# Two-layer equivariant graph network with windowed aggregation of edge messages

A Trainium2 kernel in Tile, and a series of changes to it. Each change is traced through the code, then its result is given.

The prologue multiplies the node features by the first layer's weights, stores `table[0]`, and computes `flag`, which tells whether the edges fit the planned windows. If they do, `windows` runs twice in units of four edge tiles: rows are gathered by indirect DMA, edge weights come from two matmuls, VectorE forms the products, and one-hot matmuls sum each group into PSUM before `turn` adds the sums to `sm` and `sr`. Between the aggregations `prepare` and `proceed` run the steps of node blocks, `second_nodes` in the first pass and `last_nodes` in the second, those of `proceed` once `READY` says a block's edges are summed. Otherwise the `Else` branch scatters edge messages into `acc` with accumulating DMAs and then runs the same node steps block by block. Tiles share slots by tag, the framework sets the semaphores, and in the windowed branch the matmuls issued through the `matmul` and `transpose` helpers are kept in program order.

## The inputs

The reference program's inputs, by name, type and shape:

~~~text
x: float32 [6250, 160]
src: int32 [200000]
dst: int32 [200000]
edge_attr_10: float32 [200000, 10]
edge_attr_4: float32 [200000, 4]
edge_attr_64: float32 [200000, 64]
node_vec1: float32 [6250, 1]
node_vec1_n2: float32 [6250, 1]
node_vec1_n3: float32 [6250, 1]
L0_gnn_Ws_sc_a: float32 [64, 64]
L0_gnn_Wv_sc_a: float32 [32, 32]
L0_gnn_Ws_sc_c: float32 [64, 64]
L0_gnn_Wv_sc_c: float32 [32, 32]
L0_gnn_Ws_l1_a: float32 [64, 64]
L0_gnn_Wv_l1_a: float32 [32, 32]
L0_gnn_Ws_l1_c: float32 [64, 64]
L0_gnn_Wv_l1_c: float32 [32, 32]
L0_gnn_W_fc1: float32 [10, 100]
L0_gnn_W_fc2: float32 [100, 192]
L0_gnn_Ws_l2_a: float32 [96, 96]
L0_gnn_Wv_l2_a: float32 [96, 96]
L0_gnn_Ws_l2_c: float32 [96, 96]
L0_gnn_Wv_l2_c: float32 [96, 96]
L0_gnn_Ws_l3: float32 [96, 64]
L0_gnn_Wv_l3: float32 [96, 32]
L1_gnn_lin1_ws: float32 [64, 64]
L1_gnn_lin1_wv: float32 [32, 32]
L1_gnn_fc_w1: float32 [64, 64]
L1_gnn_fc_w2: float32 [64, 224]
L1_gnn_sc_ws: float32 [64, 96]
L1_gnn_sc_wv: float32 [32, 32]
L1_gnn_lin2_ws: float32 [96, 96]
L1_gnn_lin2_wv: float32 [128, 32]
~~~

## The kernel

This version passes the check below.

~~~python
import math
from contextlib import ExitStack
import concourse.bass as bass
import concourse.tile as tile
from concourse import mybir
from concourse.masks import make_identity
from concourse._compat import with_exitstack
F32 = mybir.dt.float32
I32 = mybir.dt.int32
AF = mybir.ActivationFunctionType
OP = mybir.AluOpType
AX = mybir.AxisListType
ET = mybir.EngineType
P = 128
N = 6250
E = 200000
S, V = 64, 32
D = S + 3 * V
NB = (N + P - 1) // P
NT = (E + P - 1) // P
W = 32
TMIN, TMAX = 3, 12
NP = NB * P + W
CH = 48
EC = 8
BG = 4
ZERO = 8
ROWS = P * NB + P
EPS = 1e-5
C_S = math.sin(math.pi / 8.0)
C_X = math.cos(math.pi / 8.0)
def plan():
    groups, t = [], 0
    while t < NT:
        n = TMAX
        while n > TMIN:
            u = (t + n) / NT
            if 8 * n * u + u * math.sqrt(P * n) / 4 <= W - 1.4:
                break
            n -= 1
        n = min(n, NT - t)
        groups.append((t, n))
        t += n
    return groups
GROUPS = plan()
NG = len(GROUPS)
def ready():
    after = []
    for b in range(NB - 1):
        u = math.sqrt(P * (b + 1) / N)
        e = E * u + 4.5 * math.sqrt(E * u * (1 - u)) + 64
        after.append(next((g for g, (t, _) in enumerate(GROUPS) if t * P >= e), NG))
    return after + [NG]
READY = ready()
def zeroed(g):
    b = ZERO + 4 + (GROUPS[g][0] + GROUPS[g][1] - 1) // 4
    return NP if b >= NB else b * P
def rows_of(b):
    return min(P, N - b * P)
def edges_of(t):
    return min(P, E - t * P)
@with_exitstack
def kernel_body(ctx: ExitStack, tc: tile.TileContext, a, out):
    nc = tc.nc
    const = ctx.enter_context(tc.tile_pool(name="const", bufs=1))
    prologue = ExitStack()
    pre = prologue.enter_context(tc.tile_pool(name="pre", bufs=1))
    work = prologue.enter_context(tc.tile_pool(name="first", bufs=2))
    psum = ctx.enter_context(tc.tile_pool(name="psum", bufs=2, space=bass.MemoryType.PSUM))
    dram = ctx.enter_context(tc.tile_pool(name="dram", bufs=1, space=bass.MemoryType.DRAM))
    pair = [psum.tile([P, 512], F32, name=f"pair{k}", bufs=1) for k in range(2)]
    tail_n, tail_e = N - (NB - 1) * P, E - (NT - 1) * P
    table = [dram.tile([N, D], F32, name=f"table{i}") for i in range(2)]
    xmid = dram.tile([N, D], F32, name="xmid")
    xself = dram.tile([N, 192], F32, name="xself")
    SLOTS = (448, 640)
    acc = [dram.tile([ROWS, SLOTS[i]], F32, name=f"acc{i}") for i in range(2)]
    sm = const.tile([P, 4, NP], F32, name="sm")
    sr = const.tile([P, NP], F32, name="sr")
    def zero(b):
        c = slice(b * P, b * P + P if b < NB - 1 else NP)
        nc.vector.memset(sm[:, :, c], 0.0)
        nc.vector.memset(sr[:, c], 0.0)
    pinned = [True]
    def matmul(*args, **kw):
        r = nc.tensor.matmul(*args, **kw)
        if pinned[0]:
            tc.keep_in_program_order(r)
    def transpose(*args):
        r = nc.tensor.transpose(*args)
        if pinned[0]:
            tc.keep_in_program_order(r)
    chunks = [range(b, min(b + BG, NB - 1)) for b in range(0, NB - 1, BG)] + [range(NB - 1, NB)]
    xs = []
    for bs in chunks:
        x = work.tile([P, BG, D], F32, name="xg", bufs=len(chunks))
        if bs[0] < NB - 1:
            nc.sync.dma_start(x, a["x_main"][:, bs[0]:bs[-1] + 1, :])
        else:
            nc.sync.dma_start(x[:tail_n, 0, :], a["x_tail"])
        xs.append(x)
    first = (const.tile([P, CH, 1], I32, name="src0"), const.tile([P, CH, 4], F32, name="ea0"))
    nc.sync.dma_start(first[0], a["src_main"][:, :CH, :])
    nc.sync.dma_start(first[1], a["ea_main"][:, :CH, :])
    def spread(t, s, v, n, q):
        nc.vector.memset(t, 0.0)
        q.dma_start(t[0:S, 0:n], a[s])
        for k in range(2):
            q.dma_start(t[S + k * V:S + k * V + V, n + k * V:n + k * V + V], a[v])
    l1 = pre.tile([P, 2, P], F32, name="l1")
    l1z = pre.tile([P, 2, V], F32, name="l1z")
    spread(l1[:, 0], "Ws_l1_a", "Wv_l1_a", S, nc.scalar)
    spread(l1[:, 1], "Ws_l1_c", "Wv_l1_c", S, nc.scalar)
    ident = const.tile([P, P], F32, name="ident")
    make_identity(nc, ident)
    for j, (k, q) in enumerate((("a", nc.scalar), ("c", nc.gpsimd))):
        for r in range(0, P, V):
            q.dma_start(l1z[r:r + V, j, :], a[f"Wv_l1_{k}"])
    nv = const.tile([P, NB, 3], F32, name="nv")
    nc.gpsimd.dma_start(nv[:, :NB - 1, :], a["nv_main"])
    nc.gpsimd.dma_start(nv[:tail_n, NB - 1, :], a["nv_tail"])
    fold = const.tile([P, W], F32, name="fold")
    nc.vector.tensor_reduce(fold, ident.rearrange("p (c w) -> p w c", w=W), AX.X, OP.add)
    rest = [const.tile([P, P], F32, name=f"rest{k}") for k in range(3)]
    for t in rest:
        nc.vector.memset(t, 0.0)
    iota = const.tile([P, W], F32, name="iota")
    nc.gpsimd.iota(iota, pattern=[[1, W]], base=0, channel_multiplier=0,
                   allow_small_or_imprecise_dtypes=True)
    d = a["dst"]
    base = const.tile([1, NG], I32, name="base")
    segments, g0 = [], 0
    while g0 < NG:
        g1 = g0
        while g1 < NG and GROUPS[g1][1] == GROUPS[g0][1]:
            g1 += 1
        segments.append((g0, g1))
        g0 = g1
    for g0, g1 in segments:
        t0, n = GROUPS[g0]
        nc.gpsimd.dma_start(base[:, g0:g1], bass.AP(tensor=d.tensor, offset=d.offset + t0 * P,
                                                    ap=[[0, 1], [n * P, g1 - g0]]))
    raw = pre.tile([P, NT], I32, name="raw")
    nc.gpsimd.memset(raw[:, NT - 1:], 0)
    nc.gpsimd.dma_start(raw[:, :NT - 1], a["dst_main"][:, :, 0])
    nc.gpsimd.dma_start(raw[:tail_e, NT - 1:], a["dst_tail"])
    fc1 = [const.tile([P, 100], F32, name="fc1_0"), const.tile([P, P], F32, name="fc1_1")]
    for t in fc1:
        nc.gpsimd.memset(t, 0.0)
    nc.gpsimd.dma_start(fc1[0][0:10], a["W_fc1"])
    fc2 = [const.tile([100, 192], F32, name="fc2_0"), const.tile([P, 224], F32, name="fc2_1")]
    for c0, at, n in ((64, 0, 64), (0, 64, 64), (128, 128, 64)):
        nc.gpsimd.dma_start(fc2[0][:, at:at + n], a["W_fc2"][:, c0:c0 + n])
    w23 = pre.tile([96, 480], F32, name="w23")
    at = 0
    for k, n in (("Ws_l2_a_t", 96), ("Ws_l2_c_t", 96), ("Ws_l3", S),
                 ("Wv_l2_a_t", 96), ("Wv_l2_c_t", 96), ("Wv_l3", V)):
        nc.gpsimd.dma_start(w23[:, at:at + n], a[k])
        at += n
    rm0 = const.tile([96, 4, 2, S + V], F32, name="rm0")
    rr0 = const.tile([64, 2, 2 * V], F32, name="rr0")
    rm1 = const.tile([P, 4, 192], F32, name="rm1")
    rr1 = const.tile([P, 192], F32, name="rr1")
    for t in (rm0, rr0, rm1, rr1):
        nc.gpsimd.memset(t, 0.0)
    limits = pre.tile([1, 2, NG], F32, name="limits")
    nc.gpsimd.memset(limits[:, 0], 0.0)
    for b, g in enumerate(READY):
        if g < NG:
            nc.gpsimd.memset(limits[:, 0, g:min(READY[b + 1], NG)], float(P * (b + 1)))
    g0 = 0
    while g0 < NG:
        g1 = g0
        while g1 < NG and zeroed(g1) == zeroed(g0):
            g1 += 1
        nc.gpsimd.memset(limits[:, 1, g0:g1], float(zeroed(g0) - W))
        g0 = g1
    eps = const.tile([P, 1], F32, name="eps")
    nc.gpsimd.memset(eps, EPS)
    def turn_nodes(bs, x):
        m, n = len(bs), rows_of(bs[0])
        p = psum.tile([P, 512], F32, name="pw", bufs=3)
        for j in range(m):
            transpose(p[:, j * P:j * P + n], x[:n, j, 0:P], ident[:n, :n])
        last = work.tile([P, BG * V], F32, name="xz")
        nc.vector.tensor_copy(last[:n, :m * V].rearrange("p (j d) -> p j d", d=V), x[:n, 0:m, P:D])
        z = pair[0][:, 0:P]
        transpose(z[:m * V, :n], last[:n, :m * V], ident[:n, :n])
        xt = work.tile([P, BG * P], F32, name="xt", bufs=2)
        zt = work.tile([P, P], F32, name="zt", bufs=2)
        w = (m - 1) * P + n
        if (bs[0] // BG) % 2:
            nc.scalar.activation(xt[:, :w], p[:, :w], AF.Copy)
        else:
            nc.vector.tensor_copy(xt[:, :w], p[:, :w])
        nc.scalar.activation(zt[:m * V, :n], z[:m * V, :n], AF.Copy)
        return xt, zt
    def send_nodes(bs, xt, zt):
        n = rows_of(bs[0])
        rows = work.tile([P, BG, D], F32, name="rg", bufs=2)
        qs = []
        for j in range(len(bs)):
            tag, k = (("pg", 2), ("pn", 1), ("pg", 2), (None, 0))[j]
            p = psum.tile([P, 512], F32, name=tag, bufs=k) if tag else pair[1]
            q = p[:n, :2 * D].rearrange("p (w d) -> p w d", w=2)
            matmul(q[:, :, 0:P], xt[:, j * P:j * P + n], l1, start=True, stop=True)
            qs.append(q)
        for j, q in enumerate(qs):
            v = slice(j * V, j * V + V)
            matmul(q[:, :, P:D], zt[v, :n], l1z[v], start=True, stop=True,
                   tile_position=(j * V, 0))
        for j, (b, q) in enumerate(zip(bs, qs)):
            t = rows[:n, j, :]
            nc.scalar.activation(t, q[:, 0, :], AF.Copy, scale=nv[:n, b, 0:1])
            nc.vector.scalar_tensor_tensor(t, q[:, 1, :], nv[:n, b, 1:2], t,
                                           op0=OP.mult, op1=OP.add)
        if n == P:
            nc.sync.dma_start(
                table[0][bs[0] * P:(bs[-1] + 1) * P, :].rearrange("(j p) d -> p j d", p=P),
                rows[:, :len(bs), :])
        else:
            nc.sync.dma_start(table[0][bs[0] * P:N, :], rows[:n, 0, :])
    ones = pre.tile([1, P], F32, name="ones")
    nc.vector.memset(ones, 1.0)
    off = const.tile([P, NT], F32, name="off")
    flag = const.tile([1, 1], I32, name="flag")
    over = pre.tile([P, 1], F32, name="over")
    tops = pre.tile([1, 2], F32, name="tops")
    def check():
        basef = pre.tile([1, NG], F32, name="basef")
        nc.vector.tensor_copy(basef, base)
        nc.vector.tensor_copy(off, raw)
        p = psum.tile([P, 512], F32, name="pw", bufs=3)
        matmul(p[:, :NG], ones, basef, start=True, stop=True)
        for g0, g1 in segments:
            t0, n = GROUPS[g0]
            m = g1 - g0
            o = off[:, t0:t0 + m * n].rearrange("p (g t) -> p g t", t=n)
            nc.vector.tensor_tensor(o, o, p[:, g0:g1, None].to_broadcast([P, m, n]), OP.subtract)
        nc.vector.memset(off[tail_e:, NT - 1:], 0.0)
        ends = pre.tile([P, 2], F32, name="ends")
        nc.vector.tensor_reduce(ends[:, 0:1], off, AX.X, OP.max)
        nc.vector.tensor_reduce(ends[:, 1:2], off, AX.X, OP.min)
        nc.vector.tensor_scalar(ends[:, 0:1], ends[:, 0:1], float(W - 1), None, op0=OP.subtract)
        nc.vector.scalar_tensor_tensor(over, ends[:, 1:2], -1.0, ends[:, 0:1],
                                       op0=OP.mult, op1=OP.max)
        nc.vector.tensor_tensor(limits[:, 0], limits[:, 0], basef, OP.subtract)
        nc.vector.tensor_tensor(limits[:, 1], basef, limits[:, 1], OP.subtract)
        nc.vector.tensor_reduce(tops[:, 1:2], limits, AX.XY, OP.max)
    def checked():
        p = pair[0]
        transpose(p[:1, :P], over, ident)
        nc.vector.tensor_reduce(tops[:, 0:1], p[:1, :P], AX.X, OP.max)
        top = pre.tile([1, 1], F32, name="top")
        nc.vector.tensor_reduce(top, tops, AX.X, OP.max)
        nc.vector.tensor_scalar(flag, top, 0.0, None, op0=OP.is_le)
    previous = None
    for c, (bs, x) in enumerate(zip(chunks, xs)):
        now = bs, turn_nodes(bs, x)
        if previous:
            send_nodes(previous[0], *previous[1])
        previous = now
        if c == 5:
            check()
    send_nodes(previous[0], *previous[1])
    checked()
    r2, r3 = 1.0 / math.sqrt(2.0), 1.0 / math.sqrt(3.0)
    nc.vector.tensor_scalar(fc2[0][:, 160:], fc2[0][:, 160:], r3, None, op0=OP.mult)
    for b in range(ZERO):
        zero(b)
    wsc = [const.tile([P, 2, P], F32, name="wsc"), const.tile([V, 2, V], F32, name="wscz")]
    for j, k in enumerate("ac"):
        spread(wsc[0][:, j], f"Ws_sc_{k}", f"Wv_sc_{k}", S, nc.sync)
        nc.sync.dma_start(wsc[1][:, j], a[f"Wv_sc_{k}"])
    who = [const.tile([P, 288], F32, name="who"), const.tile([V, 2 * V], F32, name="whoz")]
    spread(who[0][:, 0:P], "lin1_ws", "lin1_wv", S, nc.sync)
    spread(who[0][:, P:], "sc_ws", "sc_wv", 96, nc.sync)
    nc.sync.dma_start(who[1][:, 0:V], a["lin1_wv"])
    nc.sync.dma_start(who[1][:, V:], a["sc_wv"])
    r32 = 1.0 / math.sqrt(32.0)
    for o, f in ((who[0][:S], 0.125), (who[0][S:], r32), (who[1], r32)):
        nc.vector.tensor_scalar(o, o, f, None, op0=OP.mult)
    own = const.tile([P, NB, 2], F32, name="own")
    gets = const.tile([P, NB, 2], F32, name="gets")
    half = const.tile([P, NB, 1], F32, name="half")
    for n, bs in ((P, slice(0, NB - 1)), (tail_n, slice(NB - 1, NB))):
        nc.vector.tensor_scalar(own[:n, bs], nv[:n, bs, 0:2], C_S, None, op0=OP.mult)
        nc.vector.tensor_scalar(half[:n, bs], nv[:n, bs, 0:1], 0.5, None, op0=OP.mult)
        m = bs.stop - bs.start
        nc.vector.scalar_tensor_tensor(
            gets[:n, bs], nv[:n, bs, 0:2], C_X / 4.0, nv[:n, bs, 2:3].to_broadcast([n, m, 2]),
            op0=OP.mult, op1=OP.mult)
    p = psum.tile([P, 512], F32, name="pw", bufs=3)
    q = p[:96, :192].rearrange("p (j d) -> p j d", j=2)
    for j in range(2):
        for o, w, m in ((q[:, j, 0:S], w23[:, j * 96:j * 96 + 96], w23[:, 192:256]),
                        (q[:, j, S:], w23[:, 256 + j * 96:352 + j * 96], w23[:, 448:480])):
            matmul(o, w, m, start=True, stop=True)
        for k in range(2):
            matmul(p[k * V:k * V + V, 192 + j * V:224 + j * V],
                   w23[:, 320 + j * 96:352 + j * 96], w23[:, 448:480], start=True, stop=True,
                   tile_position=(0, k * V))
    nc.vector.tensor_copy(rm0[0:64, 0, :, 0:S], q[0:64, :, 0:S])
    nc.vector.tensor_copy(rm0[64:96, 0, :, S:], q[64:96, :, S:])
    for c, at_c, at_d in ((1, (32, 64), 0), (2, (0, 64), 32), (3, (0, 32), 64)):
        for k, r in enumerate(at_c):
            nc.vector.tensor_copy(rm0[r:r + 32, c, :, S:], q[32 * k:32 * k + 32, :, S:])
        nc.vector.tensor_copy(rm0[at_d:at_d + 32, c, :, 0:S], q[64:96, :, 0:S])
    for k in range(2):
        nc.vector.tensor_copy(
            rr0[k * V:k * V + V, :, k * V:k * V + V],
            p[k * V:k * V + V, 192:256].rearrange("p (j d) -> p j d", j=2))
    nc.sync.dma_start(fc1[0][64:74], a["W_fc1"])
    nc.sync.dma_start(fc1[1][:64, :64], a["fc_w1"])
    nc.sync.dma_start(fc1[1][64:, 64:], a["fc_w1"])
    for r in (0, 64):
        for c0, at, n in ((64, 0, 64), (0, 64, 64), (128, 128, 96)):
            nc.sync.dma_start(fc2[1][r:r + 64, at:at + n], a["fc_w2"][:, c0:c0 + n])
    for at, n, f in ((0, 160, 0.125), (160, 32, r3 / 8), (192, 32, r2 / 8)):
        nc.vector.tensor_scalar(fc2[1][:, at:at + n], fc2[1][:, at:at + n], f, None, op0=OP.mult)
    vx, vy, vz = (slice(96 + c * V, 96 + (c + 1) * V) for c in range(3))
    ss = slice(0, 96)
    l2s, l2v = a["lin2_ws"], a["lin2_wv"]
    A0, A1, C0, C1, B, Dd, F = (l2s[0:32], l2s[32:64], l2v[0:32], l2v[32:64], l2v[64:96], l2s[64:96],
                                l2v[96:128])
    rows = (((B, vx), (A0, ss), (B, vy), (A1, ss), (B, vz)),
            ((C0, vx), (F, vz), (C1, vx), (Dd, ss), (F, vy)),
            ((F, vz), (C0, vy), (C1, vy), (F, vx), (Dd, ss)),
            ((F, vy), (Dd, ss), (C0, vz), (F, vx), (C1, vz)))
    pieces = []
    for c, parts in enumerate(rows):
        pieces += [(rm1[32 * k:32 * k + 32, c, v], w) for k, (w, v) in enumerate(parts[:4])]
        pieces.append((rr1[32 * c:32 * c + 32, parts[4][1]], parts[4][0]))
    for o, i in pieces:
        nc.sync.dma_start(o, i)
    fs, fv = 0.25 / math.sqrt(96.0), 0.25 / math.sqrt(128.0)
    for o, f in ((rm1[:, :, 0:96], fs), (rm1[:, :, 96:], fv), (rr1[:, 0:96], fs),
                 (rr1[:, 96:], fv), (rm1[32:64, 1, vz], -1.0), (rm1[96:128, 2, vx], -1.0),
                 (rm1[0:32, 3, vy], -1.0)):
        nc.vector.tensor_scalar(o, o, f, None, op0=OP.mult)
    prologue.close()
    def turned(x, work, tag, bufs):
        n = x.shape[0]
        p = psum.tile([P, 512], F32, name=tag, bufs=bufs)
        transpose(p[:, 0:n], x[:, 0:P], ident[:n, :n])
        transpose(p[:V, P:P + n], x[:, P:D], ident[:n, :n])
        xt = work.tile([P, 2, P], F32, name="xt")
        nc.scalar.activation(xt[:, 0, :n], p[:, 0:n], AF.Copy)
        nc.scalar.activation(xt[:V, 1, :n], p[:V, P:P + n], AF.Copy)
        return xt
    def mixed(xt, n, w, tag, bufs):
        p = psum.tile([P, 512], F32, name=tag, bufs=bufs)
        q = p[:n, :2 * D].rearrange("p (w d) -> p w d", w=2)
        matmul(q[:, :, 0:P], xt[:, 0, :n], w[0], start=True, stop=True)
        matmul(q[:, :, P:D], xt[:V, 1, :n], w[1], start=True, stop=True)
        return q
    def normed(y, mv):
        n = y.shape[0]
        nc.vector.bn_stats(mv[:n, 2:8], y)
        nc.vector.bn_aggr(mv[:n, 0:2], mv[:n, 2:8])
        nc.scalar.activation(mv[:n, 1:2], mv[:n, 1:2], AF.Sqrt, bias=eps[:n])
        nc.vector.reciprocal(mv[:n, 1:2], mv[:n, 1:2])
        nc.vector.tensor_scalar(y, y, mv[:n, 0:1], mv[:n, 1:2], op0=OP.subtract, op1=OP.mult)
    def second_nodes(b, work, clear):
        n = rows_of(b)
        rows = slice(b * P, b * P + n)
        st = {}
        def fetch():
            x = st["x"] = work.tile([P, D], F32, name="nx", bufs=5)
            nc.sync.dma_start(x[:n], a["x_main"][:, b, :] if b < NB - 1 else a["x_tail"])
        def self_part():
            st["xs"] = turned(st["x"][:n], work, "pn", 1)
        def self_mix():
            x = st["x"]
            q = mixed(st["xs"], n, wsc, "pn", 1)
            for k in range(2):
                nc.vector.scalar_tensor_tensor(x[:n], q[:, k, :], own[:n, b, k:k + 1], x[:n],
                                               op0=OP.mult, op1=OP.add)
        def summed():
            p = psum.tile([P, 512], F32, name="pn", bufs=1)
            q = p[:n, :2 * D].rearrange("p (w d) -> p w d", w=2)
            for c in range(4):
                l = sm[:96, c, rows]
                if c < 2:
                    matmul(q[:, :, 0:S + V], l, rm0[:, c], start=(c == 0), stop=False)
                else:
                    v = S + (c - 1) * V
                    matmul(q[:, :, 0:S], l, rm0[:, c, :, 0:S], start=False, stop=False)
                    matmul(q[:, :, v:v + V], l, rm0[:, c, :, S:], start=False, stop=False)
            matmul(q[:, :, S + V:D], sr[:64, rows], rr0, start=False, stop=True)
            y = st["x"][:n]
            for k in range(2):
                nc.vector.scalar_tensor_tensor(y, q[:, k, :], gets[:n, b, k:k + 1], y,
                                               op0=OP.mult, op1=OP.add)
            mv = work.tile([P, 8], F32, name="mv")
            normed(y, mv)
        def turn():
            st["xt"] = turned(st["x"][:n], work, "pn", 1)
        def mix():
            xt = st["xt"]
            p = psum.tile([P, 512], F32, name="pn", bufs=1)
            matmul(p[:n, 0:P], xt[:, 0, :n], who[0][:, :P], start=True, stop=True)
            matmul(p[:n, D:D + D], xt[:, 0, :n], who[0][:, P:], start=True, stop=True)
            matmul(p[:n, P:D], xt[:V, 1, :n], who[1][:, :V], start=True, stop=True)
            matmul(p[:n, 2 * D:2 * D + V], xt[:V, 1, :n], who[1][:, V:], start=True, stop=True)
            r = work.tile([P, D], F32, name="nr")
            nc.scalar.activation(r[:n], p[:n, 0:D], AF.Copy, scale=nv[:n, b, 0:1])
            nc.scalar.dma_start(table[1][rows, :], r[:n])
            o = work.tile([P, 192], F32, name="no", bufs=3)
            nc.scalar.activation(o[:n], p[:n, D:D + 192], AF.Copy)
            nc.scalar.dma_start(xself[rows, :], o[:n])
            nc.scalar.dma_start(xmid[rows, :], st["x"][:n])
            if clear:
                nc.vector.memset(sm[:, :, b * P:b * P + P], 0.0)
                nc.vector.memset(sr[:, b * P:b * P + P], 0.0)
        return [fetch, self_part, self_mix], [summed, turn, mix]
    def last_nodes(b, work, clear):
        n = rows_of(b)
        rows = slice(b * P, b * P + n)
        st = {}
        def fetch():
            x = st["x"] = work.tile([P, D], F32, name="nx", bufs=5)
            o = st["o"] = work.tile([P, 192], F32, name="no", bufs=3)
            nc.sync.dma_start(x[:n], xmid[rows, :])
            nc.sync.dma_start(o[:n], xself[rows, :])
        def summed():
            x, o = st["x"][:n], st["o"][:n]
            p = psum.tile([P, 512], F32, name="pn", bufs=1)
            q = p[:n, :192]
            matmul(q, sr[:, rows], rr1, start=True, stop=False)
            matmul(q[:, 0:160], sm[:, 0, rows], rm1[:, 0, 0:160], start=False, stop=False)
            for c in (1, 2, 3):
                v = slice(96 if c == 2 else 0, 192)
                matmul(q[:, v], sm[:, c, rows], rm1[:, c, v], start=False, stop=(c == 3))
            nc.vector.tensor_tensor(o, q, o, OP.add)
            f = nv[:n, b, 0:1]
            y = work.tile([P, D], F32, name="nr")
            nc.scalar.activation(y[:n, 0:S], o[:, 0:S], AF.Silu, scale=f)
            gate = work.tile([P, V], F32, name="gate")
            nc.scalar.activation(gate[:n], o[:, S:96], AF.Tanh, scale=half[:n, b])
            nc.vector.tensor_scalar(gate[:n], gate[:n], 1.0, half[:n, b], op0=OP.add, op1=OP.mult)
            nc.vector.tensor_tensor(
                y[:n, S:D].rearrange("p (c d) -> p c d", c=3),
                o[:, 96:192].rearrange("p (c d) -> p c d", c=3),
                gate[:n, None, :].to_broadcast([n, 3, V]), OP.mult)
            nc.vector.tensor_tensor(x, y[:n], x, OP.add)
            mv = work.tile([P, 8], F32, name="mv")
            normed(x, mv)
            nc.scalar.dma_start(out[rows, :], x)
        return [fetch], [summed]
    def windows(i, loads, work, inputs_of):
        nw = (192, 224)[i]
        scalar = lambda w, place: (w, V, 0, 2, place, 2)
        vector = lambda w, place, step, c=0, n=3: (w, 0, S + c * V, n, place, step)
        kinds = ((scalar(0, 2), scalar(S, 5), vector(128, 9, 2), vector(160, 0, 3)),
                 (scalar(0, 2), scalar(S, 10), vector(128, 9, 2), vector(160, 5, 3, 0, 2),
                  vector(160, 1, 1, 2, 1), vector(192, 0, 3)))[i]
        sums = (((5, 2, 5), (0, 2, 3), (2, 1, 3), (2, 2, 3)),
                ((9, 1, 5), (2, 1, 5), (0, 2, 5), (0, 1, 5)))[i]
        made = {}
        def scalars(c):
            t0, t1 = c * CH, min((c + 1) * CH, NT)
            m = min(t1, NT - 1) - t0
            if c == 0:
                s, e = first
            else:
                s = loads.tile([P, CH, 1], I32, name="src")
                e = loads.tile([P, CH, 4], F32, name="ea")
                nc.sync.dma_start(s[:, :m], a["src_main"][:, t0:t0 + m, :])
                nc.sync.dma_start(e[:, :m], a["ea_main"][:, t0:t0 + m, :])
            if t1 == NT:
                nc.sync.dma_start(s[:tail_e, m, :], a["src_tail"])
                nc.sync.dma_start(e[:tail_e, m, :], a["ea_tail"])
            made["c", c] = (s, e)
        def of(t):
            if ("c", t // CH) not in made:
                scalars(t // CH)
            s, e = made["c", t // CH]
            k, n = t % CH, edges_of(t)
            return s[:n, k, :], off[:n, t:t + 1], e[:n, k, :]
        def inputs(c):
            e0 = c * EC * P
            n = min(EC * P, E - e0)
            k, of_e = ((10, a["e10"]), (64, a["e64"]))[i]
            e = inputs_of[c % 3]
            for h in range(2):
                if i == 0 and n == EC * P:
                    nc.sync.dma_start(
                        e[h * 64:h * 64 + k].rearrange("p (u m) -> p u m", m=2 * P),
                        of_e[:, e0:e0 + n].rearrange("p (u h m) -> p u h m", h=2, m=2 * P)[:, :, h])
                    continue
                for u in range(0, n, 4 * P):
                    r = u + h * 2 * P
                    m = min(2 * P, n - r)
                    if m > 0:
                        nc.sync.dma_start(e[h * 64:h * 64 + k, u // 2:u // 2 + m],
                                          of_e[:, e0 + r:e0 + r + m])
            made["e", c] = e
        def hidden(u):
            t0 = 4 * u
            c = t0 // EC
            for k in (c, c + 1):
                if ("e", k) not in made and k * EC < NT:
                    inputs(k)
            e = made["e", c]
            n = min(4 * P, E - t0 * P)
            h = work.tile([P, 512], F32, name="h", bufs=2)
            at = (t0 % EC) * P // 2
            m = min(n, 2 * P)
            if i == 0:
                halves = [(0, m)] + [(1, n - m)] * (n > m)
                for j, m in halves:
                    k = slice(64 * j, 64 * j + 64)
                    matmul(pair[j][:100, :m], fc1[0][k], e[k, at:at + m], start=True, stop=True)
                for j, m in halves:
                    nc.scalar.activation(h[:100, 2 * P * j:2 * P * j + m], pair[j][:100, :m], AF.Silu)
            else:
                p = pair[u % 2]
                k = P if n > 2 * P else 64
                if n == 4 * P or n <= 2 * P:
                    parts = ((k, 0, m),)
                else:
                    parts = ((P, 0, n - 2 * P), (64, n - 2 * P, 2 * P))
                for kk, c0, c1 in parts:
                    matmul(p[:kk, c0:c1], fc1[1][:kk, :kk], e[:kk, at + c0:at + c1],
                           start=True, stop=True)
                    nc.scalar.activation(h[:kk, c0:c1], p[:kk, c0:c1], AF.Silu, scale=0.125)
            made["h", u] = h
        def weights(ps):
            for p in ps:
                pw = psum.tile([P, 512], F32, name="pw", bufs=3)
                made["w", p] = pw.rearrange("p (j d) -> p j d", j=2)
            for p, j in [(p, j) for p in ps for j in range(2)] if i == 0 else \
                    [(p, j) for j in range(2) for p in ps]:
                t = 2 * p + j
                if t < NT:
                    h, n = made["h", p // 2], edges_of(t)
                    if i == 0:
                        l, r = h[:100, (t % 4) * P:(t % 4) * P + n], fc2[0]
                    else:
                        k = slice(64 * (p % 2), 64 * (p % 2) + 64)
                        l, r = h[k, j * P:j * P + n], fc2[1][k]
                    matmul(made["w", p][:n, j, :nw], l, r, start=True, stop=True)
        def gather(p):
            g = work.tile([P, 2, D], F32, name="g", bufs=8)
            for j in range(2):
                t = 2 * p + j
                if t < NT:
                    n = edges_of(t)
                    nc.gpsimd.indirect_dma_start(
                        out=g[:n, j, :], out_offset=None, in_=table[i][:, :],
                        in_offset=bass.IndirectOffsetOnAxis(ap=of(t)[0], axis=0))
            made["g", p] = g
        def products(p):
            m = min(2, NT - 2 * p)
            n = P if m == 2 else edges_of(2 * p)
            mid = work.tile([P, 2, 14 * V], F32, name="mid", bufs=6)
            q, g = made["w", p], made["g", p]
            def parts(x, at, step, k):
                u = x[:, :, at:at + V]
                return bass.AP(tensor=u.tensor, offset=u.offset,
                               ap=[u.ap[0], u.ap[1], [step, k], [1, V]])
            for w, w_step, c, k, place, step in kinds:
                nc.vector.tensor_tensor(
                    parts(mid[:n, :m], V * place, V * step, k), parts(g[:n, :m], c, V, k),
                    parts(q[:n, :m], w, w_step, k), OP.mult)
            made["m", p] = mid
        def places(p):
            s = work.tile([P, 2, 4, W], F32, name="sel", bufs=6)
            for j in range(2):
                t = 2 * p + j
                if t < NT:
                    n = edges_of(t)
                    _, w, e = of(t)
                    made["last"] = nc.vector.scalar_tensor_tensor(
                        s[:n, j], iota[:n, None, :].to_broadcast([n, 4, W]), w,
                        e[:, :, None].to_broadcast([n, 4, W]), op0=OP.is_equal, op1=OP.mult)
            made["s", p] = s
        group_of = {}
        for g, (t0, m) in enumerate(GROUPS):
            for t in range(t0, t0 + m):
                group_of[t] = (g, t == t0, t == t0 + m - 1)
        def aggregate(t):
            g, first, last = group_of[t]
            if first:
                made["p", g] = psum.tile([P, 512], F32, name="pg", bufs=2)
            pg = made["p", g]
            n = edges_of(t)
            s, mid = made["s", t // 2], made["m", t // 2]
            for c, (at, step, k) in enumerate(sums):
                o = mid[:n, t % 2, V * at:V * at + V]
                o = bass.AP(tensor=o.tensor, offset=o.offset, ap=[o.ap[0], [V * step, k], [1, V]])
                matmul(pg[32 * c:32 * c + 32, :k * V], s[:n, t % 2, c, :], o,
                       start=first, stop=last, tile_position=(0, 32 * c))
            if last:
                r = work.tile([P, 160], F32, name="r")
                w = (96, P)[i]
                nc.scalar.activation(r[:, :w], pg[:, :w], AF.Copy)
                if i == 0:
                    nc.scalar.activation(r[:32, 96:], pg[:32, 96:160], AF.Copy)
                else:
                    for c in range(4):
                        k = slice(32 * c, 32 * c + 32)
                        nc.scalar.activation(rest[g % 3][k, k], pg[k, P:P + V], AF.Copy)
                made["r", g] = r
        def turn(g):
            r = made["r", g]
            pt = pair[g % 2][:, 2 * P:]
            if i == 0:
                transpose(pt[:96, :P], r[:, :96], ident)
                transpose(pt[:64, P:P + W], r[:32, 96:160], ident[:32, :32])
            else:
                transpose(pt[:, :P], r[:, :P], ident)
                matmul(pt[:, P:P + W], rest[g % 3], fold, start=True, stop=True)
            with tc.issue_after(made["last"].ins):
                b = nc.vector.value_load(base[0:1, g:g + 1], min_val=0, max_val=NP - W)
            at = bass.ds(b, W)
            h, k = ((96, 64), (P, P))[i]
            nc.vector.tensor_tensor(
                sm[:h, :, at], pt[:h, :P].rearrange("p (c w) -> p c w", c=4), sm[:h, :, at], OP.add)
            made["last"] = nc.vector.tensor_tensor(sr[:k, at], pt[:k, P:P + W], sr[:k, at], OP.add)
        units = (NT + 3) // 4
        pairs_of = lambda u: [p for p in (2 * u, 2 * u + 1) if 2 * p < NT]
        waiting, turned_to = [], 0
        nodes, left = (second_nodes, last_nodes)[i], list(range(NB))
        prepared, coming, going = [], [], []
        def prepare():
            if not coming and left and len(prepared) < 3:
                b = left.pop(0)
                first_, then = nodes(b, work, i == 0)
                first_.pop(0)()
                coming.extend(first_)
                coming.append((b, then))
            elif len(coming) > 1:
                coming.pop(0)()
            if len(coming) == 1:
                prepared.append(coming.pop())
        def proceed(ends):
            if not going and prepared and READY[prepared[0][0]] <= ends:
                going.extend(prepared.pop(0)[1])
            if going:
                going.pop(0)()
            return going or prepared
        for u in range(-4, units + 1):
            before = turned_to
            if i == 0 and ZERO + 4 + u < NB:
                zero(ZERO + 4 + u)
            if u + 4 < units:
                for p in pairs_of(u + 4):
                    gather(p)
            if 0 <= u + 2 < units:
                weights(pairs_of(u + 2))
            if 0 <= u + 3 < units:
                hidden(u + 3)
            if 0 <= u + 2 < units:
                for p in pairs_of(u + 2):
                    places(p)
                    products(p)
            if u >= 0:
                ended, waiting = waiting, []
                for t in range(4 * u, min(4 * u + 4, NT)):
                    if t == 4 * u + 2:
                        prepare()
                    aggregate(t)
                    if group_of[t][2]:
                        waiting.append(group_of[t][0])
                for g in ended:
                    turn(g)
                    turned_to = g + 1
                proceed(turned_to if u + 3 > units else before)
        for g in waiting:
            turn(g)
        while coming or left:
            prepare()
        while proceed(NG):
            pass
    def general(i, loads, work):
        slots = SLOTS[i]
        parts, hid = ((10, 100), (64, 64))[i]
        nw = (192, 224)[i]
        zeros = work.tile([P, 704], F32, name="zeros", bufs=1)
        nc.gpsimd.memset(zeros, 0.0)
        rows = acc[i].rearrange("(p r) d -> p r d", p=P)
        for r in range(ROWS // P):
            nc.sync.dma_start(rows[:, r, :], zeros[:, :slots])
        pos = work.tile([P, 1], F32, name="pos", bufs=1)
        nc.gpsimd.iota(pos, pattern=[[0, 1]], base=0, channel_multiplier=1,
                       allow_small_or_imprecise_dtypes=True)
        trash = work.tile([P, 1], F32, name="trash", bufs=1)
        nc.vector.tensor_scalar(trash, pos, float(N), None, op0=OP.add)
        before = work.tile([P, P], F32, name="before", bufs=1)
        nc.gpsimd.iota(before, pattern=[[1, P]], base=0, channel_multiplier=0,
                       allow_small_or_imprecise_dtypes=True)
        nc.vector.tensor_scalar(before, before, pos, None, op0=OP.is_lt)
        def body(t, n):
            at = bass.ds(t, 1) if n == P else None
            e = loads.tile([P, EC * P], F32, name="e", bufs=2)
            es = bass.ds(t * P, n) if n == P else slice(E - n, E)
            nc.sync.dma_start(e[:parts, :n], a[("e10", "e64")[i]][:, es])
            s = loads.tile([P, CH, 1], I32, name="src")
            ea = loads.tile([P, CH, 4], F32, name="ea")
            ds_ = loads.tile([P, CH], I32, name="raw")
            for o, nm in ((s[:n, 0, :], "src"), (ea[:n, 0, :], "ea"), (ds_[:n, 0:1], "dst")):
                if n == P:
                    v = a[nm + "_main"][:, at, :].rearrange("p o d -> p (o d)")
                else:
                    v = a[nm + "_tail"]
                nc.sync.dma_start(o, v)
            dstf = work.tile([P, 1], F32, name="dstf")
            nc.vector.tensor_copy(dstf[:n], ds_[:n, 0:1])
            g = work.tile([P, 2, D], F32, name="g", bufs=8)
            g = g[:n, 0, :]
            nc.gpsimd.indirect_dma_start(
                out=g, out_offset=None, in_=table[i][:, :],
                in_offset=bass.IndirectOffsetOnAxis(ap=s[:n, 0, :], axis=0))
            ph = psum.tile([P, 512], F32, name="pn", bufs=1)
            nc.tensor.matmul(ph[:hid, :n], fc1[i][:parts, :hid], e[:parts, :n],
                             start=True, stop=True)
            h = work.tile([P, 512], F32, name="h", bufs=3)
            nc.scalar.activation(h[:hid, :n], ph[:hid, :n], AF.Silu, scale=(1.0, 0.125)[i])
            pw = psum.tile([P, 512], F32, name="pw", bufs=3)
            nc.tensor.matmul(pw[:n, :nw], h[:hid, :n], fc2[i][:hid, :nw], start=True, stop=True)
            pr = psum.tile([P, 512], F32, name="pn", bufs=1)
            nc.tensor.matmul(pr[:n, :n], dstf[:n].to_broadcast([n, n]), ident[:n, :n],
                             start=True, stop=True)
            eq = work.tile([P, P], F32, name="eq", bufs=1)
            nc.vector.tensor_scalar(eq[:n, :n], pr[:n, :n], dstf[:n], None, op0=OP.is_equal)
            dup = work.tile([P, P], F32, name="dup", bufs=1)
            nc.vector.tensor_tensor(dup[:n, :n], eq[:n, :n], before[:n, :n], OP.mult)
            some = work.tile([P, 1], F32, name="some")
            nc.vector.tensor_reduce(some[:n], dup[:n, :n], AX.X, OP.max)
            to = work.tile([P, 1], I32, name="to")
            nc.vector.scalar_tensor_tensor(to[:n], some[:n], trash[:n], dstf[:n],
                                           op0=OP.mult, op1=OP.max)
            mid = work.tile([P, 704], F32, name="zeros2", bufs=1)
            A, C = [(64, V), (96, V)], [(0, V), (32, V)]
            B, Dd, F = (128, V), (160, V), (192, V)
            gs = [(0, V), (32, V)]
            gx = [(S + c * V, V) for c in range(3)]
            a0, a1 = ((A[k], gs[k], 0) for k in range(2))
            bx, by, bz = ((B, gx[c], 0) for c in range(3))
            c0, c1 = ([(C[k], gs[k], c) for c in range(4)] for k in range(2))
            dx, dy, dz = ((Dd, gx[c], 1 + c) for c in range(3))
            f = lambda v, c: (F, gx[v], c)
            if i == 0:
                put = [a0, a1, bx, dx, c0[1], c1[1], c0[2], dy, c1[2], c0[3], c1[3], dz, by, bz]
            else:
                put = [bx, a0, by, a1, c0[1], f(1, 1), c1[1], dx, f(0, 2), c0[2], c1[2], f(2, 2),
                       f(0, 3), dz, c0[3], f(1, 3), bz, f(2, 1), dy, c1[3]]
            c0 = 0
            for (w0, m), (g0, _), c in put:
                nc.vector.scalar_tensor_tensor(
                    mid[:n, c0:c0 + m], pw[:n, w0:w0 + m], ea[:n, 0, c:c + 1], g[:, g0:g0 + m],
                    op0=OP.mult, op1=OP.mult)
                c0 += m
            assert c0 == slots, (c0, slots)
            rows_ = work.tile([P, 704], F32, name="zeros", bufs=1)
            for h0 in range(0, slots, 352):
                w = min(352, slots - h0)
                pm = psum.tile([P, 512], F32, name="pg", bufs=2)
                nc.tensor.matmul(pm[:n, :w], eq[:n, :n], mid[:n, h0:h0 + w], start=True, stop=True)
                nc.scalar.activation(rows_[:n, h0:h0 + w], pm[:n, :w], AF.Copy)
            nc.gpsimd.indirect_dma_start(
                out=acc[i][:, :], out_offset=bass.IndirectOffsetOnAxis(ap=to[:n], axis=0),
                in_=rows_[:n, :slots], in_offset=None, compute_op=OP.add)
        with tc.For_i(0, NT - 1, 1) as t:
            body(t, P)
        body(NT - 1, tail_e)
        h = (96, P)[i]
        into = [(h * k, h, lambda c, k=k: sm[:h, k, c]) for k in range(4)]
        into.append((4 * h, slots - 4 * h, lambda c: sr[:slots - 4 * h, c]))
        for b in range(NB):
            n = rows_of(b)
            r = work.tile([P, 704], F32, name="zeros", bufs=1)
            nc.sync.dma_start(r[:n, :slots], acc[i][b * P:b * P + n, :])
            for c0, m, to in into:
                p = psum.tile([P, 512], F32, name="pg", bufs=2)
                nc.tensor.transpose(p[:m, :n], r[:n, c0:c0 + m], ident[:n, :n])
                nc.vector.tensor_copy(to(slice(b * P, b * P + n)), p[:m, :n])
    ok = nc.values_load(flag[0:1, 0:1], min_val=0, max_val=1)
    with tc.If(ok > 0) as cmp:
        with tc.tile_pool(name="loads", bufs=2) as loads, \
                tc.tile_pool(name="edges", bufs=2) as work:
            inputs_of = [loads.tile([P, EC * P // 2], F32, name=f"e{k}", bufs=1) for k in range(3)]
            for e in inputs_of:
                nc.vector.memset(e, 0.0)
            for i in range(2):
                windows(i, loads, work, inputs_of)
    with cmp.Else():
        pinned[0] = False
        for i in range(2):
            with tc.tile_pool(name=f"loads{i}", bufs=2) as loads, \
                    tc.tile_pool(name=f"edges{i}", bufs=2) as work:
                general(i, loads, work)
                for b in range(NB):
                    for steps in (second_nodes, last_nodes)[i](b, work, False):
                        for step in steps:
                            step()
def _blocks(name, v):
    import numpy as _np
    v = v.reshape(v.shape[0], -1)
    full = v.shape[0] // P
    main = v[:full * P].reshape(full, P, v.shape[1]).transpose(1, 0, 2)
    return {name + "_main": _np.ascontiguousarray(main),
            name + "_tail": _np.ascontiguousarray(v[full * P:])}
def kernel(**inputs):
    import numpy as _np
    import concourse.bacc as _bacc
    import concourse.tile as _tile
    from concourse import mybir as _mybir
    from concourse.bass_utils import run_bass_kernel_spmd as _run
    i = {k: _np.asarray(v) for k, v in inputs.items()}
    x = i["x"]
    vec = x[:, S:].reshape(N, V, 3).transpose(0, 2, 1).reshape(N, 3 * V)
    nv = _np.concatenate([i["node_vec1"], i["node_vec1_n2"], i["node_vec1_n3"]], axis=1)
    arrays = {
        **_blocks("x", _np.concatenate([x[:, :S], vec], axis=1)), **_blocks("nv", nv),
        **_blocks("src", i["src"]), **_blocks("dst", i["dst"]), **_blocks("ea", i["edge_attr_4"]),
        "dst": i["dst"], "e10": i["edge_attr_10"].T, "e64": i["edge_attr_64"].T,
    }
    for k, v in i.items():
        if k.startswith(("L0_gnn_", "L1_gnn_")):
            name = k[len("L0_gnn_"):]
            arrays.update({name + "_t": v.T} if "_l2_" in name else {name: v})
    arrays = {f"in_{k}": _np.ascontiguousarray(v) for k, v in arrays.items()}
    nc = _bacc.Bacc("TRN2", target_bir_lowering=False, num_devices=1)
    args = {k[3:]: nc.dram_tensor(k, v.shape, _mybir.dt.from_np(v.dtype), kind="ExternalInput").ap()
            for k, v in arrays.items()}
    out = nc.dram_tensor("out_0", (N, D), F32, kind="ExternalOutput").ap()
    with _tile.TileContext(nc) as tc:
        kernel_body(tc, args, out)
    r = _run(nc, [arrays], core_ids=[0])
    got = r.results[0]["out_0"]
    vec = got[:, S:].reshape(N, 3, V).transpose(0, 2, 1).reshape(N, 3 * V)
    return _np.ascontiguousarray(_np.concatenate([got[:, :S], vec], axis=1))
~~~

## The check

Each version is built for the chip and then run in the instruction-level simulator with its race detector on. The run must end, and the outputs must be finite and agree with the reference within bounds. A version can fail by a data race (a PSUM bank conflict among them), a semaphore race, a deadlock, NaN or inf, wrong values, a read of memory that it has not written, or a refusal by the build. The simulator fills memory that was never written with NaN and refuses most reads of bytes that still belong to an earlier tile. Tile gives a tile its slot at its first write; tiles of one tag take their slots in the order in which the code first writes them, while other ready work may be reordered; a deadlock over slots is found when the kernel is built.

## Change 1, to the kernel above

~~~diff
--- before.py
+++ after.py
@@ -406,9 +406,6 @@
             r = work.tile([P, D], F32, name="nr")
             nc.scalar.activation(r[:n], p[:n, 0:D], AF.Copy, scale=nv[:n, b, 0:1])
             nc.scalar.dma_start(table[1][rows, :], r[:n])
-            o = work.tile([P, 192], F32, name="no", bufs=3)
-            nc.scalar.activation(o[:n], p[:n, D:D + 192], AF.Copy)
-            nc.scalar.dma_start(xself[rows, :], o[:n])
             nc.scalar.dma_start(xmid[rows, :], st["x"][:n])
             if clear:
                 nc.vector.memset(sm[:, :, b * P:b * P + P], 0.0)
~~~

The change removes from `mix` in `second_nodes` the tile `o`, its copy from `p[:n, D:D + 192]` and its store to `xself`, and leaves the matmuls and the other stores as they are. Two things are to be checked: whether every row of `xself` that `fetch` in `last_nodes` loads has been written, and whether the remaining requests for the tag `no` are served with `bufs=3`.

`xself` is declared as `dram.tile([N, 192], F32, name="xself")`, and the removed line `nc.scalar.dma_start(xself[rows, :], o[:n])` stood in `mix`. After the diff two lines name `xself`: the declaration and `nc.sync.dma_start(o[:n], xself[rows, :])` in `fetch` of `last_nodes`. Both branches run `last_nodes` over all 49 blocks, so 6250 rows are loaded and none has been stored. The simulator fills such memory with NaN, and the first load, 128 rows by 192 columns for block 0, brings nothing else.

For the tag `no` the requests left are those of this `fetch`, with `bufs=3`. `prepare` calls it only while `len(prepared) < 3`, and the single step `summed` runs inside the same call of `proceed` that takes the block from `prepared`. At most three tiles are live, so three slots serve them.

The slots are sound but their content is not: `nc.vector.tensor_tensor(o, q, o, OP.add)` reads it. A chip would add whatever HBM held.

Verdict: it produces NaN or inf.

Result: the version produced NaN or inf.

~~~text
NonfiniteError: xself_74 has 24576 nan elements, 100%
~~~

## Change 2, to the kernel above

~~~diff
--- before.py
+++ after.py
@@ -72,7 +72,7 @@
     tail_n, tail_e = N - (NB - 1) * P, E - (NT - 1) * P
     table = [dram.tile([N, D], F32, name=f"table{i}") for i in range(2)]
     xmid = dram.tile([N, D], F32, name="xmid")
-    xself = dram.tile([N, 192], F32, name="xself")
+    xown = dram.tile([N, D], F32, name="xown")
     SLOTS = (448, 640)
     acc = [dram.tile([ROWS, SLOTS[i]], F32, name=f"acc{i}") for i in range(2)]
     sm = const.tile([P, 4, NP], F32, name="sm")
@@ -361,13 +361,25 @@
         nc.scalar.activation(mv[:n, 1:2], mv[:n, 1:2], AF.Sqrt, bias=eps[:n])
         nc.vector.reciprocal(mv[:n, 1:2], mv[:n, 1:2])
         nc.vector.tensor_scalar(y, y, mv[:n, 0:1], mv[:n, 1:2], op0=OP.subtract, op1=OP.mult)
-    def second_nodes(b, work, clear):
+    owned = set()
+    def own_nodes(b, work):
+        n = rows_of(b)
+        rows = slice(b * P, b * P + n)
+        (fetch, self_part, self_mix), _ = second_nodes(b, work, False, "ne")
+        def store():
+            nc.scalar.dma_start(xown[rows, :], self_mix()[:n])
+            owned.add(b)
+        return [fetch, self_part, store]
+    def second_nodes(b, work, clear, name="nx"):
         n = rows_of(b)
         rows = slice(b * P, b * P + n)
         st = {}
         def fetch():
-            x = st["x"] = work.tile([P, D], F32, name="nx", bufs=5)
-            nc.sync.dma_start(x[:n], a["x_main"][:, b, :] if b < NB - 1 else a["x_tail"])
+            x = st["x"] = work.tile([P, D], F32, name=name, bufs=4 if name == "nx" else 1)
+            if b in owned:
+                nc.sync.dma_start(x[:n], xown[rows, :])
+            else:
+                nc.sync.dma_start(x[:n], a["x_main"][:, b, :] if b < NB - 1 else a["x_tail"])
         def self_part():
             st["xs"] = turned(st["x"][:n], work, "pn", 1)
         def self_mix():
@@ -376,6 +388,7 @@
             for k in range(2):
                 nc.vector.scalar_tensor_tensor(x[:n], q[:, k, :], own[:n, b, k:k + 1], x[:n],
                                                op0=OP.mult, op1=OP.add)
+            return x
         def summed():
             p = psum.tile([P, 512], F32, name="pn", bufs=1)
             q = p[:n, :2 * D].rearrange("p (w d) -> p w d", w=2)
@@ -400,29 +413,31 @@
             xt = st["xt"]
             p = psum.tile([P, 512], F32, name="pn", bufs=1)
             matmul(p[:n, 0:P], xt[:, 0, :n], who[0][:, :P], start=True, stop=True)
-            matmul(p[:n, D:D + D], xt[:, 0, :n], who[0][:, P:], start=True, stop=True)
             matmul(p[:n, P:D], xt[:V, 1, :n], who[1][:, :V], start=True, stop=True)
-            matmul(p[:n, 2 * D:2 * D + V], xt[:V, 1, :n], who[1][:, V:], start=True, stop=True)
             r = work.tile([P, D], F32, name="nr")
             nc.scalar.activation(r[:n], p[:n, 0:D], AF.Copy, scale=nv[:n, b, 0:1])
             nc.scalar.dma_start(table[1][rows, :], r[:n])
-            o = work.tile([P, 192], F32, name="no", bufs=3)
-            nc.scalar.activation(o[:n], p[:n, D:D + 192], AF.Copy)
-            nc.scalar.dma_start(xself[rows, :], o[:n])
             nc.scalar.dma_start(xmid[rows, :], st["x"][:n])
             if clear:
                 nc.vector.memset(sm[:, :, b * P:b * P + P], 0.0)
                 nc.vector.memset(sr[:, b * P:b * P + P], 0.0)
-        return [fetch, self_part, self_mix], [summed, turn, mix]
+        return [fetch] + [self_part, self_mix] * (b not in owned), [summed, turn, mix]
     def last_nodes(b, work, clear):
         n = rows_of(b)
         rows = slice(b * P, b * P + n)
         st = {}
         def fetch():
-            x = st["x"] = work.tile([P, D], F32, name="nx", bufs=5)
-            o = st["o"] = work.tile([P, 192], F32, name="no", bufs=3)
+            x = st["x"] = work.tile([P, D], F32, name="nx", bufs=4)
             nc.sync.dma_start(x[:n], xmid[rows, :])
-            nc.sync.dma_start(o[:n], xself[rows, :])
+        def self_part():
+            st["xs"] = turned(st["x"][:n], work, "pn", 1)
+        def self_mix():
+            xt = st["xs"]
+            p = psum.tile([P, 512], F32, name="pn", bufs=1)
+            matmul(p[:n, 0:160], xt[:, 0, :n], who[0][:, P:], start=True, stop=True)
+            matmul(p[:n, 160:192], xt[:V, 1, :n], who[1][:, V:], start=True, stop=True)
+            o = st["o"] = work.tile([P, 192], F32, name="no", bufs=4)
+            nc.scalar.activation(o[:n], p[:n, 0:192], AF.Copy)
         def summed():
             x, o = st["x"][:n], st["o"][:n]
             p = psum.tile([P, 512], F32, name="pn", bufs=1)
@@ -447,7 +462,7 @@
             mv = work.tile([P, 8], F32, name="mv")
             normed(x, mv)
             nc.scalar.dma_start(out[rows, :], x)
-        return [fetch], [summed]
+        return [fetch, self_part, self_mix], [summed]
     def windows(i, loads, work, inputs_of):
         nw = (192, 224)[i]
         scalar = lambda w, place: (w, V, 0, 2, place, 2)
@@ -624,15 +639,23 @@
         waiting, turned_to = [], 0
         nodes, left = (second_nodes, last_nodes)[i], list(range(NB))
         prepared, coming, going = [], [], []
+        later, early = list(range(NB // 2, NB)) if i == 0 else [], []
         def prepare():
-            if not coming and left and len(prepared) < 3:
+            if early:
+                early.pop(0)()
+            elif not coming and left and len(prepared) < 2:
                 b = left.pop(0)
+                if b in later:
+                    later.remove(b)
                 first_, then = nodes(b, work, i == 0)
                 first_.pop(0)()
                 coming.extend(first_)
                 coming.append((b, then))
             elif len(coming) > 1:
                 coming.pop(0)()
+            elif later:
+                early.extend(own_nodes(later.pop(0), work))
+                early.pop(0)()
             if len(coming) == 1:
                 prepared.append(coming.pop())
         def proceed(ends):
@@ -788,6 +811,7 @@
                 windows(i, loads, work, inputs_of)
     with cmp.Else():
         pinned[0] = False
+        owned.clear()
         for i in range(2):
             with tc.tile_pool(name=f"loads{i}", bufs=2) as loads, \
                     tc.tile_pool(name=f"edges{i}", bufs=2) as work:
~~~

The change moves the `sc` product into `last_nodes` in place of `xself`, and lets idle `prepare` calls compute the self part of later blocks into `xown`. Two things are to be checked: whether every row of `xown` that `fetch` loads was stored earlier in the branch that runs, and whether the slots of `nx`, `ne`, `xt` and `no` free in the order the steps claim them.

`store` issues `nc.scalar.dma_start(xown[rows, :], self_mix()[:n])` and then `owned.add(b)`; `fetch` loads `xown` only `if b in owned`. `prepare` tests `if early:` first, so the three steps of a block from `later` finish before `left` is popped again, and a block popped from `left` first is removed from `later`. Each load therefore follows the store of the same rows, and the framework makes it wait for that store. `owned.clear()` precedes the `Else` loop, where every `fetch` of `second_nodes` reads `a["x_main"]` or `a["x_tail"]`.

In `windows` a `fetch` into `nx` needs an empty `coming` and `len(prepared) < 2`: one prepared block, one in `going` and the new one take three of four slots. The one `ne` slot is last read in `store`, ahead of the next own `fetch`. `early` starts only with `coming` empty, so one `xt` waits for a self mix and one for `mix`, two of two. `no` is claimed in `self_mix` and read in `summed`, two of four. Every release precedes the claim that needs it.

Verdict: it passes the check.

Result: the version passed the check.

## Change 3, on top of change 2

~~~diff
--- before.py
+++ after.py
@@ -427,7 +427,7 @@
         rows = slice(b * P, b * P + n)
         st = {}
         def fetch():
-            x = st["x"] = work.tile([P, D], F32, name="nx", bufs=4)
+            x = st["x"] = work.tile([P, D], F32, name="nx", bufs=5)
             nc.sync.dma_start(x[:n], xmid[rows, :])
         def self_part():
             st["xs"] = turned(st["x"][:n], work, "pn", 1)
@@ -641,9 +641,7 @@
         prepared, coming, going = [], [], []
         later, early = list(range(NB // 2, NB)) if i == 0 else [], []
         def prepare():
-            if early:
-                early.pop(0)()
-            elif not coming and left and len(prepared) < 2:
+            if not coming and left and len(prepared) < 2:
                 b = left.pop(0)
                 if b in later:
                     later.remove(b)
@@ -653,8 +651,9 @@
                 coming.append((b, then))
             elif len(coming) > 1:
                 coming.pop(0)()
-            elif later:
-                early.extend(own_nodes(later.pop(0), work))
+            elif early or later:
+                if not early:
+                    early.extend(own_nodes(later.pop(0), work))
                 early.pop(0)()
             if len(coming) == 1:
                 prepared.append(coming.pop())
@@ -811,7 +810,6 @@
                 windows(i, loads, work, inputs_of)
     with cmp.Else():
         pinned[0] = False
-        owned.clear()
         for i in range(2):
             with tc.tile_pool(name=f"loads{i}", bufs=2) as loads, \
                     tc.tile_pool(name=f"edges{i}", bufs=2) as work:
~~~

The change lets `prepare` serve `left` and `coming` ahead of the steps in `early`, gives `nx` in `last_nodes` five buffers and drops `owned.clear()`. Two things are to be checked: whether the two `xt` slots cover all tiles of `turned` live between any `self_part` and its `store`, and whether each `xown` row that the `Else` branch loads was written in that branch.

Units 0 to 5 prepare blocks 0 and 1; then three units serve each block of `later`, so unit 60 fetches block 42 and unit 61 runs its `self_part`, whose `xt` waits for `store`. `READY[0]` is 20 and group 19 is turned in unit 60. Unit 61 therefore runs `summed` of block 0, unit 62 fetches block 2 and runs `turn`, and unit 63 runs `self_part` of block 2 ahead of `mix`: three `xt` tiles against two slots.

In the `Else` branch `owned` still holds the blocks that `store` added while the `If` branch was traced, 24 to 41 among them. `fetch` there loads `xown` rows that this branch does not store.

Both faults come later than a third. `windows(0)` and `windows(1)` share the pool named `edges`. `second_nodes` requests `nx` with 4, `fetch` in `last_nodes` with `bufs=5`. One tag has one set of slots, so the `tile()` call in `windows(1)` is refused, before slots are given out and before `Else` is traced.

Verdict: the build refuses it.

Result: the version was refused by the build.

~~~text
AssertionError: In a pool, same tags must have the same bufs, align_bytes and offset, but bufs 5 != 4 or align_bytes 32 != 32 or offset None != None for nx
  line 810, in kernel_body: windows(i, loads, work, inputs_of)
  line 685, in windows: prepare()
  line 649, in prepare: first_.pop(0)()
  line 430, in fetch: x = st["x"] = work.tile([P, D], F32, name="nx", bufs=5)
~~~

## Change 4, on top of change 2

~~~diff
--- before.py
+++ after.py
@@ -90,7 +90,7 @@
         r = nc.tensor.transpose(*args)
         if pinned[0]:
             tc.keep_in_program_order(r)
-    chunks = [range(b, min(b + BG, NB - 1)) for b in range(0, NB - 1, BG)] + [range(NB - 1, NB)]
+    chunks = [range(NB - 1, NB)] + [range(b, min(b + BG, NB - 1)) for b in range(0, NB - 1, BG)]
     xs = []
     for bs in chunks:
         x = work.tile([P, BG, D], F32, name="xg", bufs=len(chunks))
@@ -104,18 +104,21 @@
     nc.sync.dma_start(first[1], a["ea_main"][:, :CH, :])
     def spread(t, s, v, n, q):
         nc.vector.memset(t, 0.0)
+        fill(t, s, v, n, q)
+    def fill(t, s, v, n, q):
         q.dma_start(t[0:S, 0:n], a[s])
         for k in range(2):
             q.dma_start(t[S + k * V:S + k * V + V, n + k * V:n + k * V + V], a[v])
     l1 = pre.tile([P, 2, P], F32, name="l1")
     l1z = pre.tile([P, 2, V], F32, name="l1z")
-    spread(l1[:, 0], "Ws_l1_a", "Wv_l1_a", S, nc.scalar)
-    spread(l1[:, 1], "Ws_l1_c", "Wv_l1_c", S, nc.scalar)
+    nc.vector.memset(l1, 0.0)
     ident = const.tile([P, P], F32, name="ident")
     make_identity(nc, ident)
     for j, (k, q) in enumerate((("a", nc.scalar), ("c", nc.gpsimd))):
-        for r in range(0, P, V):
-            q.dma_start(l1z[r:r + V, j, :], a[f"Wv_l1_{k}"])
+        fill(l1[:, j], f"Ws_l1_{k}", f"Wv_l1_{k}", S, q)
+        w = a[f"Wv_l1_{k}"]
+        q.dma_start(l1z[:, j, :], bass.AP(tensor=w.tensor, offset=w.offset,
+                                          ap=[[0, P // V], [V, V], [1, V]]))
     nv = const.tile([P, NB, 3], F32, name="nv")
     nc.gpsimd.dma_start(nv[:, :NB - 1, :], a["nv_main"])
     nc.gpsimd.dma_start(nv[:tail_n, NB - 1, :], a["nv_tail"])
~~~

The change puts the tail block first in `chunks`, clears `l1` with one memset, splits its loads over two queues and fills each half of `l1z` with one DMA. Two things are to be checked: whether the repeating source pattern puts row `r` mod `V` of the weight on partition `r` of `l1z`, and whether `turn_nodes` and `send_nodes` touch only valid rows with the tail first.

The source pattern `[[0, P // V], [V, V], [1, V]]` counts 4 repeats with step 0, 32 rows with step 32, and 32 columns. The weight is a contiguous 32 by 32 array, so element (k, r, c) is row r, column c. The destination `l1z[:, j, :]` is 128 partitions of 32 elements; the same 4096 elements in order put (k, r, c) on partition 32k + r. Partition r thus holds row r mod `V`. The Trainium skill, "DMA: Bandwidth & Descriptors", allows a source to repeat. `nc.vector.memset(l1, 0.0)` covers both halves, and the `fill` loads into `l1` are ordered after it.

With the tail first, `bs` is block 48, `m` is 1 and `n` is `rows_of(48)`, 106. The load fills `x[:tail_n, 0, :]`. `turn_nodes` reads `x[:n, j, 0:P]` and `x[:n, 0:m, P:D]` and copies `w` = 106 columns of `xt` and `zt[:32, :106]`. `send_nodes` uses those 106 columns and stores `table[0][bs[0] * P:N, :]`. The other twelve chunks keep `n == P`.

Verdict: it passes the check.

Result: the version passed the check.

## Change 5, on top of change 2

~~~diff
--- before.py
+++ after.py
@@ -375,7 +375,7 @@
         rows = slice(b * P, b * P + n)
         st = {}
         def fetch():
-            x = st["x"] = work.tile([P, D], F32, name=name, bufs=4 if name == "nx" else 1)
+            x = st["x"] = work.tile([P, D], F32, name=name, bufs=5 if name == "nx" else 2)
             if b in owned:
                 nc.sync.dma_start(x[:n], xown[rows, :])
             else:
@@ -811,7 +811,6 @@
                 windows(i, loads, work, inputs_of)
     with cmp.Else():
         pinned[0] = False
-        owned.clear()
         for i in range(2):
             with tc.tile_pool(name=f"loads{i}", bufs=2) as loads, \
                     tc.tile_pool(name=f"edges{i}", bufs=2) as work:
~~~

The change gives `second_nodes` five buffers for `nx` and two for `ne`, and drops the `owned.clear()` at the start of the `Else` branch. Two things are to be checked: whether the pool `work` accepts and holds these counts beside the `bufs=4` that `last_nodes` names for `nx`, and whether every `xown` row that `second_nodes` loads in the `Else` branch is written when that branch runs.

The branch `If` opens one pool named `edges` as `work` and calls `windows(i, loads, work, inputs_of)` for both values of `i`. In `windows(0)`, `fetch` of `second_nodes` requests `nx` with `bufs=5 if name == "nx" else 2`. In `windows(1)`, `fetch` of `last_nodes` requests the same tag with `bufs=4`. Both widths are `[P, D]`, and the growth of 1280 bytes per partition is not what decides. Tiles of one tag in a pool share one set of slots, so the tag has one count. The first `prepare` of `windows(1)` names another, and the `tile()` call is refused.

`owned` is filled by `store` while the `If` branch is traced. Without the clearing, `second_nodes` in the `Else` branch finds those blocks in it, and `fetch` emits `nc.sync.dma_start(x[:n], xown[rows, :])`, although `store` belongs to the other branch. That is a second fault, which needs the `Else` branch to run. `windows(1)` is traced before that branch, so the build stops at the counts of `nx`.

Verdict: the build refuses it.

Result: the version was refused by the build.

~~~text
AssertionError: In a pool, same tags must have the same bufs, align_bytes and offset, but bufs 4 != 5 or align_bytes 32 != 32 or offset None != None for nx
  line 811, in kernel_body: windows(i, loads, work, inputs_of)
  line 686, in windows: prepare()
  line 651, in prepare: first_.pop(0)()
  line 430, in fetch: x = st["x"] = work.tile([P, D], F32, name="nx", bufs=4)
~~~

## Change 6, to the kernel above

~~~diff
--- before.py
+++ after.py
@@ -400,9 +400,7 @@
             xt = st["xt"]
             p = psum.tile([P, 512], F32, name="pn", bufs=1)
             matmul(p[:n, 0:P], xt[:, 0, :n], who[0][:, :P], start=True, stop=True)
-            matmul(p[:n, D:D + D], xt[:, 0, :n], who[0][:, P:], start=True, stop=True)
             matmul(p[:n, P:D], xt[:V, 1, :n], who[1][:, :V], start=True, stop=True)
-            matmul(p[:n, 2 * D:2 * D + V], xt[:V, 1, :n], who[1][:, V:], start=True, stop=True)
             r = work.tile([P, D], F32, name="nr")
             nc.scalar.activation(r[:n], p[:n, 0:D], AF.Copy, scale=nv[:n, b, 0:1])
             nc.scalar.dma_start(table[1][rows, :], r[:n])
~~~

The change removes from `mix` in `second_nodes` the two matmuls that write columns `D` to `2 * D + V` of `p`, and keeps the copies and stores that follow. Two things are to be checked: whether columns `0:D` of `p` are fully written before `r` is copied, and whether every column of `p` that the copy into `o` reads is written in this tile.

Two matmuls remain on `p` in `mix`: `p[:n, 0:P]` writes columns 0:128 and `p[:n, P:D]` writes 128:160. Both have `start=True` and cover all `n` rows, so columns `0:D` are complete when `nc.scalar.activation(r[:n], p[:n, 0:D], AF.Copy, scale=nv[:n, b, 0:1])` reads them. That place holds.

The next copy is `nc.scalar.activation(o[:n], p[:n, D:D + 192], AF.Copy)`, which reads columns 160:352. Not one of these is written in this tile. The tag `pn` has one slot, so the bank was last used by earlier tiles. `summed` wrote columns 0:320 there. `turned` then wrote 0:128 on all partitions and 128:256 on the first 32. So columns 160:256 of 32 partitions belong to a tile of `turned`, the rest up to 320 to the tile of `summed`, and 320:352 to neither.

The simulator refuses most reads of bytes that still belong to an earlier tile, and the copy into `o` is such a read. On a chip it would send stale values to `xself`.

Verdict: it reads memory that it has not written, or goes out of bounds.

Result: the version read memory that it had not written, or went out of bounds.

~~~text
RuntimeError: Attempt to read data for psum tensor pn_5204 (id: 218) accessed memory that's potentially conflicting with
  - pn_5041 (line 380, id: 210)
  - pn_5177 (line 344, id: 217)
~~~

## Change 7, to the kernel above

~~~diff
--- before.py
+++ after.py
@@ -419,10 +419,17 @@
         rows = slice(b * P, b * P + n)
         st = {}
         def fetch():
-            x = st["x"] = work.tile([P, D], F32, name="nx", bufs=5)
-            o = st["o"] = work.tile([P, 192], F32, name="no", bufs=3)
+            x = st["x"] = work.tile([P, D], F32, name="nx", bufs=4)
             nc.sync.dma_start(x[:n], xmid[rows, :])
-            nc.sync.dma_start(o[:n], xself[rows, :])
+        def self_part():
+            st["xs"] = turned(st["x"][:n], work, "pn", 1)
+        def self_mix():
+            xt = st["xs"]
+            p = psum.tile([P, 512], F32, name="pn", bufs=1)
+            matmul(p[:n, 0:160], xt[:, 0, :n], who[0][:, P:], start=True, stop=True)
+            matmul(p[:n, 160:192], xt[:V, 1, :n], who[1][:, V:], start=True, stop=True)
+            o = st["o"] = work.tile([P, 192], F32, name="no", bufs=4)
+            nc.scalar.activation(o[:n], p[:n, 0:192], AF.Copy)
         def summed():
             x, o = st["x"][:n], st["o"][:n]
             p = psum.tile([P, 512], F32, name="pn", bufs=1)
~~~

The change drops the `xself` load from `fetch` in `last_nodes`, defines `self_part` and `self_mix` there to compute `o`, and alters the buffer counts of `nx` and `no`. Two things are to be checked: whether the counts named for `nx` and `no` agree with those in `second_nodes` and suffice, and whether the steps that `last_nodes` returns set `st["o"]` before `summed` reads it.

`second_nodes` requests `nx` with `bufs=5`, and `fetch` in `last_nodes` now requests it with `bufs=4`. In the `If` branch `windows(0)` and `windows(1)` share the pool `edges`, and tiles of one tag share one set of slots, so both requests must name one count. Four slots would be enough for `last_nodes`, which keeps at most three blocks prepared, but the agreement is missing. For `no`, `mix` names 3 and `self_mix` names 4.

`last_nodes` still ends with `return [fetch], [summed]`. `self_part` and `self_mix` are defined but not in that list, so the request for `no` with 4 is not made and `st["o"]` is not set. `summed` opens with `x, o = st["x"][:n], st["o"][:n]` and would find no such key, a second fault.

The order decides which is met. In `windows(1)` the first `prepare` calls `first_.pop(0)()`, which is `fetch`, while `summed` runs only from a later `proceed`. The `tile()` call for `nx` is refused there, and the build ends.

Verdict: the build refuses it.

Result: the version was refused by the build.

~~~text
AssertionError: In a pool, same tags must have the same bufs, align_bytes and offset, but bufs 4 != 5 or align_bytes 32 != 32 or offset None != None for nx
  line 795, in kernel_body: windows(i, loads, work, inputs_of)
  line 670, in windows: prepare()
  line 638, in prepare: first_.pop(0)()
  line 422, in fetch: x = st["x"] = work.tile([P, D], F32, name="nx", bufs=4)
~~~
